# A change to a kernel

A Trainium2 kernel in raw Bass. Each change is traced through the code before it is run; then its result is given, and at the end why.

## The inputs

From the reference program:

~~~python
kernel_name = 'mk_adj_preln_d2_adj_r2_fb5e5c'
~~~

The reference program's inputs, by name, type and shape:

~~~text
x: float32 [128, 64, 256]
adj: float32 [64, 64]
L0_gnn_Wq: float32 [256, 256]
L0_gnn_Wk: float32 [256, 256]
L0_gnn_Wv: float32 [256, 256]
L1_gnn_w3_w: float32 [256, 512]
L1_gnn_w3_b: float32 [256]
L1_gnn_u3_w: float32 [256, 256]
L1_gnn_u3_b: float32 [256]
L1_gnn_w4_w: float32 [256, 512]
L1_gnn_w4_b: float32 [256]
L1_gnn_w5_w: float32 [256, 512]
L1_gnn_w5_b: float32 [256]
L1_gnn_u5_w: float32 [256, 256]
L1_gnn_u5_b: float32 [256]
~~~

## The kernel

This version passes the check below. Parts that the changes do not touch are left out, as marked.

~~~python
import concourse.bass as bass
from concourse import mybir
from contextlib import ExitStack
def gated_graph_kernel(nc, x, adj, adj_t, wq, wk, wv_t, w3_t, b3, u3_t, bu3, w4_t, b4, w5_t, b5,
                       u5_t, bu5, out):
    f32 = mybir.dt.float32
    f32r = mybir.dt.float32r
    ALU = mybir.AluOpType
    ACT = mybir.ActivationFunctionType
    P = 128
    B, N, D = x.shape
    C = D // P
    Q = 4
    T = Q * P
    G = B * N // T
    PAIRS = G // 2
    EPS = 1e-5
    K = 32
# ... lines 19 to 27 stand in the diff
        return TOK_START.index(name) if name in TOK_START else FEA_START.index(name)
    def use_in_round(name, i):
        if name in TOK_ROUND:
            return i * len(TOK_ROUND) + (len(TOK_START) + TOK_ROUND.index(name))
        return i * len(FEA_ROUND) + (len(FEA_START) + FEA_ROUND.index(name))
    def use_in_end(name):
        if name == "final 0":
            return len(TOK_START) + (PAIRS - 1) * len(TOK_ROUND)
        return len(FEA_START) + (PAIRS - 1) * len(FEA_ROUND) + FEA_END.index(name)
    ctx = ExitStack()
    with ctx:
        def sb(name, shape, dt=f32):
# ... lines 40 to 46 stand in the diff
        mask = sb("mask", [P, Q, P])
        ident = sb("ident", [P, P])
        ones = sb("ones", [P, 1])
# ... lines 50 to 55 left out
        x_s = [sb(f"x_s{s}", [P, Q, D]) for s in range(2)]
        resid = [sb(f"resid{s}", [P, Q, D]) for s in range(2)]
        h0 = [sb(f"h0{s}", [P, Q, D]) for s in range(2)]
# ... lines 59 to 61 left out
        h_hi = [sb(f"h_hi{s}", [P, C, T], f32r) for s in range(2)]
        h_lo = [sb(f"h_lo{s}", [P, C, T], f32r) for s in range(2)]
# ... lines 64 to 76 left out
        hx = sb("hx", [P, Q, D])
        hx_back = sb("hx_back", [P, BL, Q, C, K])
        hxT = sb("hxT", [P, C, T])
        hxT_hi = sb("hxT_hi", [P, C, T], f32r)
        hxT_lo = sb("hxT_lo", [P, C, T], f32r)
        q_s = sb("q_s", [P, C, T])
        v_hi = sb("v_hi", [P, Q, D], f32r)
        v_lo = sb("v_lo", [P, Q, D], f32r)
        S = sb("S", [P, Q, P])
        S_hi = sb("S_hi", [P, Q, P], f32r)
        S_lo = sb("S_lo", [P, Q, P], f32r)
# ... lines 88 to 96 left out
        raw = {"w3": r_s, "w4": z_s, "w5": c_s}
# ... lines 98 to 100 left out
        sum4 = o_s[0][:, 2:4, :].rearrange("p a b -> p (a b)")
        sumz = o_s[1][:, 0:2, :].rearrange("p a b -> p (a b)")
        sum5 = o_s[1][:, 2:4, :].rearrange("p a b -> p (a b)")
        gate = ctx.enter_context(nc.psum_tensor("gate", [P, C, T], f32))
        cand = ctx.enter_context(nc.psum_tensor("cand", [P, C, T], f32))
        tok = ctx.enter_context(nc.psum_tensor("tok", [P, Q, D], f32))
        fea = ctx.enter_context(nc.psum_tensor("fea", [P, C, T], f32))
        tokT = tok[:].rearrange("p (c a) d -> p c (a d)", c=C)
        feaS = fea[:, 0, :].rearrange("p (q n) -> p q n", n=P)
        HQ = Q // 2
        hx_trip = nc.dram_tensor("hx_trip", (2, P, Q * D), f32, kind="Internal").ap()
        h0_trip = nc.dram_tensor("h0_trip", (2, P, Q * D), f32, kind="Internal").ap()
        h_trip = nc.dram_tensor("h_trip", (P, Q * D), f32, kind="Internal").ap()
# ... lines 114 to 120 stand in the diff
        sum3_ready = sem("sum3_ready")
        m_full, w_sum, w_hi_ready, w_lo_ready, bias_ready = (
            sem("m_full"), sem("w_sum"), sem("w_hi_ready"), sem("w_lo_ready"), sem("bias_ready"))
        tok_full, fea_full, fea_taken = sem("tok_full"), sem("fea_full"), sem("fea_taken")
        tok_taken = sem("tok_taken")
        h_is_turned, h_out, h_in, t_ready = sem("h_is_turned"), sem("h_out"), sem("h_in"), sem("t_ready")
        final_ready = sem("final_ready")
        norm_full, norm_taken = sem("norm_full"), sem("norm_taken")
        r_full, z_full, c_full = sem("r_full"), sem("z_full"), sem("c_full")
        r_ready, z_ready, c_ready = sem("r_ready"), sem("z_ready"), sem("c_ready")
        rh_ready, rh_hi_ready, rh_lo_ready = sem("rh_ready"), sem("rh_hi_ready"), sem("rh_lo_ready")
        diff_ready, prod_ready, upd_ready = sem("diff_ready"), sem("prod_ready"), sem("upd_ready")
        h_hi_ready, a_hi_ready = sem("h_hi_ready"), sem("a_hi_ready")
        h_lo_ready = sem("h_lo_ready")
        h_new_ready = sem("h_new_ready")
# ... lines 136 to 141 left out
        hx_ready, h0_ready = sem("hx_ready"), sem("h0_ready")
        hxT_hi_ready, v_hi_ready = sem("hxT_hi_ready"), sem("v_hi_ready")
        hx_out, hx_in, hxT_turned, hxT_lo_ready = sem("hx_out"), sem("hx_in"), sem("hxT_turned"), sem("hxT_lo_ready")
        hxT_copied = sem("hxT_copied")
        h0_out, h0_in, h_lo_new = sem("h0_out"), sem("h0_in"), sem("h_lo_new")
        h0_plain = sem("h0_plain")
        S_hi_ready, S_lo_ready = sem("S_hi_ready"), sem("S_lo_ready")
# ... lines 149 to 152 left out
        def graph_pair(q):
            return slice(q * P, (q + 1) * P)
# ... lines 155 to 157 left out
        def _(sp):
            def load_x(g, s):
                sp.dma_start(x_s[s][:], x_g[g]).then_inc(x_in[s], 16)
# ... lines 161 to 172 left out
            def turn_h0(g, s):
                sp.wait_ge(h0_ready, Q * (g + 1))
                sp.dma_start(h0_trip[s], h0_blk[:].rearrange("p q d -> p (q d)")).then_inc(h0_out, 16)
                sp.wait_ge(h0_out, 16 * (g - 1))
                blocks_back(h0_back, h0_trip[s], h0_in)
            def turn_state(w, final_of=None):
                sp.wait_ge(h_is_turned, 2 * w)
                sp.dma_start(h_trip, h_turned[:].rearrange("p a q c f -> p (a q c f)")).then_inc(h_out, 16)
                if final_of is not None:
                    sp.wait_ge(final_ready, final_of + 1)
                sp.wait_ge(h_out, 16 * w + 16)
                blocks_back(h_back, h_trip, h_in)
# ... lines 185 to 210 stand in the diff
                turn_state(6 * i + 1)
                sp.wait_ge(resid_ready, 2 * i + 2)
                load_x(2 * i + 3, 1)
# ... lines 214 to 240 left out
        def _(pool):
# ... lines 242 to 252 left out
            def inverse_norm(taken, count):
                pool.wait_ge(taken, count)
                nc.gpsimd.tensor_tensor(rnorm[:], norm2[:], minus_half[:], ALU.pow).then_inc(rnorm_ready, 1)
            def h0_in_order(g, s):
# ... lines 257 to 259 left out
                for q in range(Q):
                    last = nc.gpsimd.tensor_copy(h0[s][:, q, :].rearrange("p (c b f) -> p c b f", c=C, b=BL),
                                                 h0_b[:, :, :, :, q])
                last.then_inc(h0_plain, 1)
            def keep_resid(g, s, final_of=None):
                pool.wait_ge(h0_ready, Q * (g + 1))
                if final_of is not None:
                    pool.wait_ge(final_ready, final_of + 1)
                pool.wait_ge(fence_done[2], g)
                nc.gpsimd.tensor_tensor(fence[:, 2:3], ones[:], ones[:], ALU.mult).then_inc(fence_done[2], 1)
                nc.gpsimd.tensor_copy(resid[s][:], x_s[s][:]).then_inc(resid_ready, 1)
# ... lines 271 to 291 stand in the diff
                keep_resid(2 * i + 2, 0, 2 * i)
                pool.wait_ge(h_is_turned, 12 * i + 14)
                keep_resid(2 * i + 3, 1, 2 * i + 1)
        @block.tensor
        def _(pe):
            def product(dst, lhs, rhs, start, stop):
                (l_hi, l_lo), (r_hi, r_lo) = lhs, rhs
                nc.tensor.matmul(dst, l_hi, r_hi, start=start, stop=False, skip_group_check=True)
                nc.tensor.matmul(dst, l_hi, r_lo, start=False, stop=False, skip_group_check=True)
                return nc.tensor.matmul(dst, l_lo, r_hi, start=False, stop=stop, skip_group_check=True)
            def weight(n, c, o):
                return W_hi[n][:, c, o * P:(o + 1) * P], W_lo[n][:, c, o * P:(o + 1) * P]
            def linear(dst, n, o, hi, lo, start, stop):
                for c in range(C):
                    last = product(dst, weight(n, c, o), (hi[:, c, :], lo[:, c, :]),
                                   start and c == 0, stop and c == C - 1)
                return last
            def tok_wait(n, b):
                if isinstance(n, int) and n == 0:
                    return
                pe.wait_ge(tok_taken, 2 * n + (b - 1))
            def tok_done(n):
                pe.wait_ge(tok_taken, 2 * n + 2)
            def fea_wait(n, b):
# ... lines 316 to 339 stand in the diff
                            last = product(tok[:, q, :], (hxT_hi[:, c, graph_pair(q)], hxT_lo[:, c, graph_pair(q)]),
                                           (W_hi["v"][:, c, :], W_lo["v"][:, c, :]), c == 0, c == C - 1)
                    last.then_inc(tok_full, 1)
            def scores(n, n_q):
                pe.wait_ge(fea_taken, 2 * n_q + 2)
                fea_wait(n, 0)
                fea_wait(n, 1)
                for q in range(Q):
                    for c in range(C):
                        last = nc.tensor.matmul(feaS[:, q, :], hxT[:, c, graph_pair(q)], q_s[:, c, graph_pair(q)],
                                                start=c == 0, stop=c == C - 1)
                last.then_inc(fea_full, 2)
            def norm_products(dst):
                for b in range(HQ):
                    two = sq[:, 2 * b:2 * b + 2, :].rearrange("p q n -> p (q n)")
                    last = nc.tensor.matmul(dst[:, 2 * b:2 * b + 2], two, of_half[:], start=True, stop=True)
                return last
            def norms_start(g, n_fea):
                pe.wait_ge(sq_ready, g + 1)
                fea_wait(n_fea, 1)
                last = norm_products(fea[:, 1, 0:Q])
# ... lines 361 to 369 stand in the diff
                pe.wait_ge(v_hi_ready, 2 * g + 2)
                tok_done(n_v)
                for b in range(2):
                    tok_wait(n_tok, b)
                    for q in range(HQ * b, HQ * b + HQ):
                        last = product(tok[:, q, :], (S_hi[:, q, :], S_lo[:, q, :]),
                                       (v_hi[:, q, :], v_lo[:, q, :]), True, True)
                    last.then_inc(tok_full, 1)
            def transpose_state(w, o, n):
                pe.wait_ge(upd_ready, 2 * w)
                for b in range(2):
                    tok_wait(n, b)
                    for q in range(HQ * b, HQ * b + HQ):
                        for c in range(C):
                            last = nc.tensor.transpose(tok[:, q, c * P:(c + 1) * P], h[o][:, c, graph_pair(q)], ident[:])
                    last.then_inc(tok_full, 1)
            def adjacency(c, src, n):
                fea_wait(n, c)
                for q in range(Q):
# ... lines 389 to 406 stand in the diff
                    for o in range(C):
                        last = product(gate[:, o, :], weight("w4", c, o), (a_hi[s][:, c, :], a_lo[s][:, c, :]),
                                       False, c == C - 1)
                        if c == C - 1:
# ... lines 411 to 423 stand in the diff
                    if o == 1 and norm is not None:
                        pe.wait_ge(norm_taken, norm)
                    linear(cand[:, o, :], "w5", o, a_hi[s], a_lo[s], True, False)
            def candidate_rh(w, s):
                if isinstance(w, int) and w == 0:
                    pe.wait_ge(w_lo_ready, len(names))
                pe.wait_ge(rh_hi_ready, 2 * w + 2)
                pe.wait_ge(rh_lo_ready, 2 * w + 2)
                for o in range(C):
                    linear(cand[:, o, :], "u5", o, rh_hi, rh_lo, False, True).then_inc(c_full, 1)
            def window(i, k, use, attention=True, new=True):
# ... lines 435 to 437 left out
                elif attention and k == 5:
                    weighted_sum(2 * i + 3, use("sum Y"), use("v Y"))
                if k == 0:
                    pe.wait_ge(h_lo_new, 4 * i + 2)
                elif k == 1:
# ... lines 443 to 450 stand in the diff
                    values(2 * i + 2, use("v X"))
                    scores(use("rel X"), use("q X"))
                elif attention and k == 4:
# ... lines 454 to 470 left out
                if attention and k == 2:
                    norms(2 * i + 2, w)
                elif attention and k == 4:
                    norms(2 * i + 3, w)
# ... lines 475 to 514 stand in the diff
                for k in (1, 2, 3, 4, 5):
                    window(i, k, lambda name: use_in_round(name, i))
                window(i + 1, 0, lambda name: use_in_round(name, i))
# ... lines 518 to 522 left out
        def _(act):
            def copy(dst, src):
                return nc.scalar.activation(dst, src, ACT.Copy)
            def tok_wait(n, b):
# ... lines 527 to 534 stand in the diff
                dst, done = (hx, hx_ready) if n == 0 else (h0[s], h0_ready)
                dst_b = hx_b if n == 0 else h0_b
                for q in range(Q):
                    out, src = dst[:, q, :], x_s[s][:, q, :]
                    if in_blocks:
                        out = dst_b[:, :, :, :, q]
# ... lines 541 to 562 stand in the diff
            def split_state(w, o):
                for c in range(C):
                    act.wait_ge(upd_ready, 2 * w + (c - 1))
                    copy(h_hi[o][:, c, :], h[o][:, c, :]).then_inc(h_hi_ready, 1)
            def take_back(w):
                act.wait_ge(h_in, 16 * BL * w)
                for c in range(C):
                    copy(t_s[:, :, c * P:(c + 1) * P].rearrange("p q (b f) -> p q b f", b=BL),
                         h_back[:, :, :, c, :].rearrange("p b q f -> p q b f")).then_inc(t_ready, 1)
# ... lines 572 to 581 stand in the diff
                    copy(h_hi[s][:, c, :], h[s][:, c, :]).then_inc(h_hi_ready, 1)
            def reset_sigmoid(w):
                for c in range(C):
# ... lines 585 to 598 left out
            def candidate_tanh(w):
                for c in range(C):
                    act.wait_ge(c_full, 2 * w + (c + 1))
                    nc.scalar.activation(c_s[:, c, :], cand[:, c, :], ACT.Tanh,
                                         bias=b_c[:, c:c + 1]).then_inc(c_ready, 1)
            def window(i, k, use, attention=True, new=True):
# ... lines 605 to 628 left out
                else:
                    update_sigmoid(w)
                    if k in (1, 2, 4):
# ... lines 632 to 641 stand in the diff
                    split_a(o, 1, use("adj %d" % k))
            n = use_in_start
# ... lines 644 to 679 stand in the diff
                window(i + 1, 0, lambda name: use_in_round(name, i))
            for k in (1, 2, 3, 4):
                window(PAIRS - 1, k, use_in_end, attention=False)
            window(PAIRS - 1, 5, use_in_end, attention=False, new=False)
        @block.vector
        def _(dve):
            def sub(dst, a, b):
                return nc.vector.tensor_tensor(dst, a, b, ALU.subtract)
            def tok_wait(n, b):
                dve.wait_ge(tok_full, 2 * n + (b + 1))
            def fea_wait(n, b):
                dve.wait_ge(fea_full, 2 * n + (b + 1))
            def split_weight(n, name, src):
                dve.wait_ge(w_hi_ready, n)
                sub(W_lo[name][:].rearrange("p c n -> p (c n)"), src,
                    W_hi[name][:].rearrange("p c n -> p (c n)")).then_inc(w_lo_ready, 1)
            def statistics(n, g, s, at):
                if n == 0:
# ... lines 698 to 705 stand in the diff
                for q in range(Q):
                    nc.vector.bn_aggr(mv[n][:, q, :], bn[n][:, q, :]).then_inc(mv_ready[n], 1)
                dve.wait_ge(mv_ready[n], Q * (g + 1))
                nc.vector.tensor_scalar(vare[n][:], mv[n][:, :, 1], EPS, None, ALU.add).then_inc(vare_ready[n], 1)
            def shifts(n, g):
# ... lines 711 to 722 stand in the diff
                dve.wait_ge(hx_in, 16 * BL * (g - 1))
                for c in range(C):
                    turn(hxT, hx_back[:, :, :, c, :], c).then_inc(hxT_turned, 1)
            def split_hx(g):
# ... lines 727 to 738 stand in the diff
                    sub(v_lo[:, part, :], tok[:, part, :], v_hi[:, part, :]).then_inc(tok_taken, 1)
            def mask_scores(n):
                fea_wait(n, 1)
                nc.vector.tensor_tensor(S[:], feaS, mask[:], ALU.mult).then_inc(fea_taken, 2)
            def split_S(g):
                dve.wait_ge(S_hi_ready, g + 1)
                sub(S_lo[:], S[:], S_hi[:]).then_inc(S_lo_ready, 1)
            def norms_by_token(src):
                for e in range(2):
                    for a in range(2):
                        last = nc.vector.tensor_copy(norm2[half(e), :].rearrange("p (b a) -> p b a", a=2)[:, :, a],
                                                     src[half(a), :].rearrange("p (b e) -> p b e", e=2)[:, :, e])
                return last
            def take_norm_start(n):
                fea_wait(n, 1)
                norms_by_token(fea[:, 1, 0:Q]).then_inc(fea_taken, 2)
            def take_norm(count):
                dve.wait_ge(norm_full, count)
                norms_by_token(cand[:, 1, 0:Q]).then_inc(norm_taken, 1)
# ... lines 758 to 765 left out
            def split_state(w, o):
                for c in range(C):
                    dve.wait_ge(h_hi_ready, 2 * w + (c + 3))
                    sub(h_lo[o][:, c, :], h[o][:, c, :], h_hi[o][:, c, :]).then_inc(h_lo_ready, 1)
            def split_a(v, s, c):
                dve.wait_ge(a_hi_ready, 2 * v + (c + 1))
                sub(a_lo[s][:, c, :], fea[:, c, :], a_hi[s][:, c, :]).then_inc(fea_taken, 1)
            def turn_h0(g, s):
                dve.wait_ge(h0_in, 16 * BL * (g - 1))
                for c in range(C):
                    turn(h[s], h0_back[:, :, :, c, :], c).then_inc(h_new_ready, 1)
            def split_new(v, s):
# ... lines 778 to 788 stand in the diff
                for b in range(2):
                    part = slice(HQ * b, HQ * b + HQ)
                    tok_wait(n, b)
                    nc.vector.tensor_tensor(o_s[s][:, part, :], tok[:, part, :], resid[s][:, part, :],
                                            ALU.add).then_inc(tok_taken, 1)
# ... lines 794 to 830 left out
            def split_rh(w):
                for c in range(C):
                    dve.wait_ge(rh_hi_ready, 2 * w + (c + 1))
                    sub(rh_lo[:, c, :], rh[:, c, :], rh_hi[:, c, :]).then_inc(rh_lo_ready, 1)
            def window(i, k, use, attention=True, new=True):
# ... lines 836 to 844 stand in the diff
                    dve.wait_ge(h_new_ready, 4 * i + 4)
                    reset_state(w, s)
                    if attention:
# ... lines 848 to 907 left out
                else:
                    final(2 * i - 2, 0, w - 1, i - 1)
                    dve.wait_ge(h_new_ready, 4 * i + 2)
# ... lines 911 to 916 left out
            n = use_in_start
            dve.sem_inc(h_lo_new, 4)
# ... lines 919 to 973 stand in the diff
                    window(i, k, lambda name: use_in_round(name, i))
                window(i + 1, 0, lambda name: use_in_round(name, i))
# ... lines 976 to 1005 left out
~~~

## The check

Each version is built for the chip and then run in the instruction-level simulator with its race detector on. The run must end, and the outputs must be finite and agree with the reference within bounds. A version can fail by a data race, a semaphore race, a deadlock, NaN or inf, wrong values, a read of memory that it has not written, or a refusal by the build. The simulator fills memory that was never written with NaN and refuses most reads of bytes that still belong to an earlier tile.

## Change 1, to the kernel above

~~~diff
--- before.py
+++ after.py
@@ -19,9 +19,9 @@
     BL = P // K
     x_g = x.rearrange("b n d -> (b n) d").rearrange("(g q p) d -> g p q d", q=Q, p=P)
     out_g = out.rearrange("b n d -> (b n) d").rearrange("(g q p) d -> g p q d", q=Q, p=P)
-    TOK_START = ["split x 0", "v 0", "split x 1", "sum 0", "v 1", "new first", "sum 1", "new 0"]
+    TOK_START = ["split x 0", "v 0", "sum 0", "v 1", "sum 1", "new 0"]
     TOK_ROUND = ["v X", "sum X", "v Y", "sum Y"]
-    FEA_START = ["q 0", "rel 0", "norm 0", "q 1", "rel 1", "adj first", "norm 1", "adj 0"]
+    FEA_START = ["q 0", "rel 0", "norm 0", "q 1", "rel 1", "adj first", "adj 0"]
     FEA_ROUND = ["adj 1", "q X", "rel X", "adj 2", "adj 3", "q Y", "rel Y", "adj 4", "adj 5", "adj 0"]
     FEA_END = ["adj 1", "adj 2", "adj 3", "adj 4"]
     def use_in_start(name):
@@ -40,7 +40,7 @@
             return ctx.enter_context(nc.sbuf_tensor(name, shape, dt))
         def sem(name):
             return ctx.enter_context(nc.semaphore(name))
-        names = ("m", "v", "u3", "w4", "wz", "w5", "u5")
+        names = ("m", "v", "u3", "w4", "w5", "wz", "u5")
         W_hi = {n: sb(f"W_hi_{n}", [P, C, D], f32r) for n in names}
         W_lo = {n: sb(f"W_lo_{n}", [P, C, D], f32r) for n in names}
         adjT = sb("adjT", [P, P])
@@ -114,7 +114,10 @@
         def blocks(t):
             return t[:].rearrange("p q d -> p (q d)").rearrange("p (b q c f) -> p c b f q", b=BL, q=Q, c=C)
         hx_b, h0_b = blocks(hx), blocks(h0_blk)
-        attn_w_in, adj_in, gate_w_in, bias_in = sem("attn_w_in"), sem("adj_in"), sem("gate_w_in"), sem("bias_in")
+        x_first = [sem("x_first0"), sem("x_first1")]
+        qk_in, v_w_in, mask_in, adj_in, bias_in = sem("qk_in"), sem("v_w_in"), sem("mask_in"), sem("adj_in"), sem("bias_in")
+        gate_w_in = {n: sem(f"{n}_in") for n in ("w4", "u3", "w5", "w3", "u5")}
+        m_hi_ready, turned_full, turned_taken = sem("m_hi_ready"), sem("turned_full"), sem("turned_taken")
         x_in = [sem("x_in0"), sem("x_in1")]
         stored = [sem("stored0"), sem("stored1")]
         const_zero, const_ready = sem("const_zero"), sem("const_ready")
@@ -185,26 +188,36 @@
             for s in range(2):
                 sp.sem_inc(stored[s], 16)
             sp.sem_inc(h_out, 16)
-            load_x(0, 0)
+            sp.sem_inc(x_in[0], 16)
+            for b in range(2):
+                part = slice(HQ * b, HQ * b + HQ)
+                sp.dma_start(x_s[0][:, part, :], x_g[0][:, part, :]).then_inc(x_first[b], 16)
             sp.dma_start(raw["q"].rearrange("p (c n) -> p c n", c=C),
-                         wq.rearrange("(c p) n -> p c n", p=P)).then_inc(attn_w_in, 16)
+                         wq.rearrange("(c p) n -> p c n", p=P)).then_inc(qk_in, 16)
             sp.dma_start(raw["k"].rearrange("p (c n) -> p c n", c=C),
-                         wk.rearrange("(c p) n -> p c n", p=P)).then_inc(attn_w_in, 16)
+                         wk.rearrange("(c p) n -> p c n", p=P)).then_inc(qk_in, 16)
+            load_x(1, 1)
             sp.dma_start(raw["v"].rearrange("p (c n) -> p c n", c=C),
-                         wv_t.rearrange("(c p) n -> p c n", p=P)).then_inc(attn_w_in, 16)
-            load_x(1, 1)
+                         wv_t.rearrange("(c p) n -> p c n", p=P)).then_inc(v_w_in, 16)
+            def load_w(name, src):
+                sp.dma_start(raw[name][:].rearrange("p a (c n) -> p (a c) n", n=D),
+                             src.rearrange("(c p) n -> p c n", p=P)).then_inc(gate_w_in[name], 16)
+            def load_u(name, src):
+                sp.dma_start(raw[name].rearrange("p (c n) -> p c n", c=C),
+                             src.rearrange("(c p) n -> p c n", p=P)).then_inc(gate_w_in[name], 16)
+            load_w("w4", w4_t)
+            load_u("u3", u3_t)
             sp.wait_ge(const_zero, 1)
             for e in range(2):
                 part = slice(e * N, (e + 1) * N)
+                for q in range(Q):
+                    sp.dma_start(mask[part, q, part], adj).then_inc(mask_in, 16)
+            load_w("w5", w5_t)
+            load_w("w3", w3_t)
+            for e in range(2):
+                part = slice(e * N, (e + 1) * N)
                 sp.dma_start(adjT[part, part], adj_t).then_inc(adj_in, 16)
-                for q in range(Q):
-                    sp.dma_start(mask[part, q, part], adj).then_inc(adj_in, 16)
-            for name, src in (("w4", w4_t), ("w3", w3_t), ("w5", w5_t)):
-                sp.dma_start(raw[name][:].rearrange("p a (c n) -> p (a c) n", n=D),
-                             src.rearrange("(c p) n -> p c n", p=P)).then_inc(gate_w_in, 16)
-            for name, src in (("u3", u3_t), ("u5", u5_t)):
-                sp.dma_start(raw[name].rearrange("p (c n) -> p c n", c=C),
-                             src.rearrange("(c p) n -> p c n", p=P)).then_inc(gate_w_in, 16)
+            load_u("u5", u5_t)
             for n, src in enumerate((b3, bu3, b4, b5, bu5)):
                 sp.dma_start(b_in[:, n, :], src).then_inc(bias_in, 16)
             def round_of(i, more=True):
@@ -271,21 +284,22 @@
             nc.gpsimd.tensor_tensor(fence[:, 4:5], ones[:], ones[:], ALU.mult).then_inc(fence_done[3], 1)
             n = use_in_start
             inverse_std(0, 0)
+            pool.wait_ge(hx_ready, Q)
             inverse_std(0, 1)
             inverse_norm(fea_taken, 2 * n("norm 0") + 2)
             inverse_std(1, 0)
-            inverse_norm(fea_taken, 2 * n("norm 1") + 2)
+            inverse_norm(norm_taken, 1)
             keep_resid(0, 0)
             inverse_std(1, 1)
             keep_resid(1, 1)
             with pool.Fori(0, PAIRS - 1) as i:
                 inverse_std(0, 2 * i + 2)
                 inverse_std(0, 2 * i + 3)
-                inverse_norm(norm_taken, 2 * i + 1)
+                inverse_norm(norm_taken, 2 * i + 2)
                 inverse_std(1, 2 * i + 2)
                 pool.wait_ge(h_is_turned, 12 * i + 8)
                 h0_in_order(2 * i + 2, 0)
-                inverse_norm(norm_taken, 2 * i + 2)
+                inverse_norm(norm_taken, 2 * i + 3)
                 inverse_std(1, 2 * i + 3)
                 pool.wait_ge(h_is_turned, 12 * i + 12)
                 h0_in_order(2 * i + 3, 1)
@@ -316,24 +330,36 @@
                 if isinstance(n, int) and n == 0:
                     return
                 pe.wait_ge(fea_taken, 2 * n + (b - 1))
-            def transpose_hx(g, n):
-                pe.wait_ge(hx_ready, Q * (g + 1))
-                for c in range(C):
-                    tok_wait(n, c)
-                    for q in range(Q):
-                        last = nc.tensor.transpose(tokT[:, c, graph_pair(q)], hx[:, q, c * P:(c + 1) * P], ident[:])
-                    last.then_inc(tok_full, 1)
-            def queries(g, n, n_hx=None):
+            def transpose_hx(g, dst, full):
+                for q in range(Q):
+                    pe.wait_ge(hx_ready, Q * g + q + 1)
+                    for c in range(C):
+                        last = nc.tensor.transpose(dst[:, c, graph_pair(q)], hx[:, q, c * P:(c + 1) * P], ident[:])
+                        if q == Q - 1:
+                            last.then_inc(full, 1)
+            def queries_start(g, n, lo_ready):
+                for o in range(C):
+                    fea_wait(n, o)
+                    for c in range(C):
+                        pe.wait_ge(hxT_hi_ready, 2 * g + (c + 1))
+                        nc.tensor.matmul(fea[:, o, :], weight("m", c, o)[0], hxT_hi[:, c, :], start=c == 0, stop=False,
+                                         skip_group_check=True)
+                    for c in range(C):
+                        nc.tensor.matmul(fea[:, o, :], weight("m", c, o)[1], hxT_hi[:, c, :], start=False, stop=False,
+                                         skip_group_check=True)
+                    for c in range(C):
+                        pe.wait_ge(lo_ready, c + 1)
+                        last = nc.tensor.matmul(fea[:, o, :], weight("m", c, o)[0], hxT_lo[:, c, :], start=False,
+                                                stop=c == C - 1, skip_group_check=True)
+                    last.then_inc(fea_full, 1)
+            def queries(g, n):
                 pe.wait_ge(hxT_hi_ready, 2 * g + 2)
-                if n_hx is not None:
-                    tok_done(n_hx)
-                else:
-                    pe.wait_ge(hxT_lo_ready, 2 * g - 2)
+                pe.wait_ge(hxT_lo_ready, 2 * g - 2)
                 for c in range(C):
                     fea_wait(n, c)
                     linear(fea[:, c, :], "m", c, hxT_hi, hxT_lo, True, True).then_inc(fea_full, 1)
-            def values(g, n):
-                for b in range(2):
+            def values(g, n, halves=(0, 1)):
+                for b in halves:
                     tok_wait(n, b)
                     for q in range(HQ * b, HQ * b + HQ):
                         for c in range(C):
@@ -361,9 +387,22 @@
                 last.then_inc(fea_full, 2)
             def norms(g, w):
                 pe.wait_ge(sq_ready, g + 1)
-                pe.wait_ge(c_ready, 2 * w + 2)
+                if isinstance(w, int) and w == 0:
+                    pe.wait_ge(turned_taken, 4)
+                else:
+                    pe.wait_ge(c_ready, 2 * w + 2)
                 last = norm_products(cand[:, 1, 0:Q])
                 last.then_inc(norm_full, 1)
+            def weighted_sum_start(g, n_tok):
+                pe.wait_ge(S_hi_ready, g + 1)
+                pe.wait_ge(S_lo_ready, g + 1)
+                for b in range(2):
+                    pe.wait_ge(v_hi_ready, 2 * g + (b + 1))
+                    tok_wait(n_tok, b)
+                    for q in range(HQ * b, HQ * b + HQ):
+                        last = product(tok[:, q, :], (S_hi[:, q, :], S_lo[:, q, :]),
+                                       (v_hi[:, q, :], v_lo[:, q, :]), True, True)
+                    last.then_inc(tok_full, 1)
             def weighted_sum(g, n_tok, n_v):
                 pe.wait_ge(S_hi_ready, g + 1)
                 pe.wait_ge(S_lo_ready, g + 1)
@@ -389,18 +428,26 @@
                     last = nc.tensor.matmul(fea[:, c, graph_pair(q)], src[:, q, c * P:(c + 1) * P], adjT[:],
                                             start=True, stop=True)
                 last.then_inc(fea_full, 1)
-            def transpose_new(g, s, n):
-                for c in range(C):
-                    tok_wait(n, c)
-                    for q in range(Q):
-                        last = nc.tensor.transpose(tokT[:, c, graph_pair(q)], h0[s][:, q, c * P:(c + 1) * P], ident[:])
-                    last.then_inc(tok_full, 1)
-            def reset_gate(w, s, n_a):
+            def transpose_new(g, s, dst, full):
+                for q in range(Q):
+                    pe.wait_ge(h0_ready, Q * g + q + 1)
+                    for c in range(C):
+                        last = nc.tensor.transpose(dst[:, c, graph_pair(q)], h0[s][:, q, c * P:(c + 1) * P], ident[:])
+                        if q == Q - 1:
+                            last.then_inc(full, 1)
+            def reset_gate_h_start():
+                pe.wait_ge(h_hi_ready, 2)
+                pe.wait_ge(w_lo_ready, 3)
+                for o in range(C):
+                    for c in range(C):
+                        pe.wait_ge(turned_taken, c + 3)
+                        product(gate[:, o, :], weight("u3", c, o), (h_hi[0][:, c, :], h_lo[0][:, c, :]), c == 0, False)
+            def reset_gate_h(w, s):
                 pe.wait_ge(h_hi_ready, 2 * w + 2)
                 for o in range(C):
-                    if not (isinstance(w, int) and w == 0):
-                        pe.wait_ge(z_ready, 2 * w + (o - 1))
+                    pe.wait_ge(z_ready, 2 * w + (o - 1))
                     linear(gate[:, o, :], "u3", o, h_hi[s], h_lo[s], True, False)
+            def reset_gate_a(w, s, n_a):
                 for c in range(C):
                     pe.wait_ge(a_hi_ready, 2 * w + (c + 1))
                     pe.wait_ge(fea_taken, 2 * n_a + (c + 1))
@@ -411,13 +458,13 @@
                             last.then_inc(r_full, 1)
             def update_gate(w, s):
                 if isinstance(w, int) and w == 0:
-                    pe.wait_ge(w_lo_ready, 5)
+                    pe.wait_ge(w_lo_ready, 6)
                 for o in range(C):
                     pe.wait_ge(r_ready, 2 * w + (o + 1))
                     linear(gate[:, o, :], "wz", o, a_hi[s], a_lo[s], False, True).then_inc(z_full, 1)
             def candidate_a(w, s, norm=None):
                 if isinstance(w, int) and w == 0:
-                    pe.wait_ge(w_lo_ready, 6)
+                    pe.wait_ge(w_lo_ready, 5)
                 for o in range(C):
                     if not (isinstance(w, int) and w == 0):
                         pe.wait_ge(c_ready, 2 * w + (o - 1))
@@ -443,8 +490,9 @@
                     pe.wait_ge(h_lo_new, 4 * i + 4)
                 else:
                     pe.wait_ge(h_lo_ready, 8 * i + 2 * (k - 1))
-                reset_gate(w, s, use("adj %d" % (k - 1)) if k > 1 else use_in_round("adj 0" if k else "adj 5", i - 1))
-                candidate_a(w, s, 2 * i + (k - 1) // 2 if attention and k in (3, 5) else None)
+                reset_gate_h(w, s)
+                reset_gate_a(w, s, use("adj %d" % (k - 1)) if k > 1 else use_in_round("adj 0" if k else "adj 5", i - 1))
+                candidate_a(w, s, 2 * i + (k + 1) // 2 if attention and k in (3, 5) else None)
                 update_gate(w, s)
                 if attention and k == 2:
                     queries(2 * i + 2, use("q X"))
@@ -475,40 +523,43 @@
             pe.wait_ge(const_ready, 1)
             for _ in range(16):
                 nc.tensor.matmul(cand[:, 0, 0:P], ident[:], ident[:], start=True, stop=True)
-            pe.wait_ge(attn_w_in, 48)
+            pe.wait_ge(qk_in, 32)
             for c in range(C):
                 for e in range(C):
                     last = nc.tensor.matmul(gate[:, 0, c * D:(c + 1) * D], raw["q"][:, e * D + c * P:e * D + (c + 1) * P],
                                             raw["k"][:, e * D:(e + 1) * D], start=e == 0, stop=e == C - 1)
             last.then_inc(m_full, 1)
             n = use_in_start
-            transpose_hx(0, n("split x 0"))
+            transpose_hx(0, tokT, tok_full)
             pe.wait_ge(w_lo_ready, 1)
-            queries(0, n("q 0"), n("split x 0"))
+            queries_start(0, n("q 0"), tok_taken)
             pe.wait_ge(w_lo_ready, 2)
-            values(0, n("v 0"))
+            pe.wait_ge(hxT_copied, 2)
+            values(0, n("v 0"), (0,))
             scores(n("rel 0"), n("q 0"))
-            transpose_hx(1, n("split x 1"))
+            values(0, n("v 0"), (1,))
             norms_start(0, n("norm 0"))
-            weighted_sum(0, n("sum 0"), n("v 0"))
-            queries(1, n("q 1"), n("split x 1"))
+            transpose_hx(1, cand, turned_full)
+            weighted_sum_start(0, n("sum 0"))
+            queries_start(1, n("q 1"), turned_taken)
             values(1, n("v 1"))
+            pe.wait_ge(hxT_copied, 4)
             scores(n("rel 1"), n("q 1"))
-            pe.wait_ge(h0_ready, Q)
-            transpose_new(0, 0, n("new first"))
+            transpose_new(0, 0, cand, turned_full)
+            pe.wait_ge(adj_in, 32)
             adjacency(0, h0[0], n("adj first"))
             adjacency(1, h0[0], n("adj first"))
+            reset_gate_h_start()
+            norms(1, 0)
+            weighted_sum_start(1, n("sum 1"))
             pe.wait_ge(w_lo_ready, 4)
-            norms_start(1, n("norm 1"))
-            weighted_sum(1, n("sum 1"), n("v 1"))
-            tok_done(n("new first"))
-            reset_gate(0, 0, n("adj first"))
+            reset_gate_a(0, 0, n("adj first"))
+            candidate_a(0, 0, 1)
             update_gate(0, 0)
-            candidate_a(0, 0)
-            pe.wait_ge(h0_ready, 2 * Q)
-            transpose_new(1, 1, n("new 0"))
+            tok_done(n("sum 1"))
+            transpose_new(1, 1, tokT, tok_full)
+            candidate_rh(0, 0)
             adjacency(0, h0[1], n("adj 0"))
-            candidate_rh(0, 0)
             adjacency(1, h0[1], n("adj 0"))
             tok_done(n("new 0"))
             with pe.Fori(0, PAIRS - 1) as i:
@@ -527,8 +578,8 @@
                 act.wait_ge(tok_full, 2 * n + (b + 1))
             def fea_wait(n, b):
                 act.wait_ge(fea_full, 2 * n + (b + 1))
-            def split_weight(n, name, src):
-                act.wait_ge(w_sum, n)
+            def split_weight(done, n, name, src):
+                act.wait_ge(done, n)
                 copy(W_hi[name][:].rearrange("p c n -> p (c n)"), src).then_inc(w_hi_ready, 1)
             def normalise(n, g, s, in_blocks=False):
                 act.wait_ge(shift_ready[n], g + 1)
@@ -541,22 +592,26 @@
                         src = src.rearrange("p (c b f) -> p c b f", c=C, b=BL)
                     nc.scalar.activation(out, src, ACT.Relu, bias=shift[n][:, q:q + 1],
                                          scale=rstd[n][:, q:q + 1]).then_inc(done, 1)
-            def split_hx_start(n):
-                for c in range(C):
-                    tok_wait(n, c)
-                    copy(hxT[:, c, :], tokT[:, c, :]).then_inc(hxT_copied, 1)
-                    copy(hxT_hi[:, c, :], tokT[:, c, :]).then_inc(hxT_hi_ready, 1)
+            def split_hx_start(src, full, taken):
+                for c in range(C):
+                    act.wait_ge(full, c + 1)
+                    copy(hxT_hi[:, c, :], src[:, c, :]).then_inc(hxT_hi_ready, 1)
+                for c in range(C):
+                    act.wait_ge(taken, c + 1)
+                    copy(hxT[:, c, :], src[:, c, :]).then_inc(hxT_copied, 1)
             def split_hx(g):
                 for c in range(C):
                     act.wait_ge(hxT_turned, 2 * g + (c - 3))
                     copy(hxT_hi[:, c, :], hxT[:, c, :]).then_inc(hxT_hi_ready, 1)
-            def split_v(n):
-                for b in range(2):
+            def split_v(n, halves=(0, 1)):
+                for b in halves:
                     tok_wait(n, b)
                     copy(v_hi[:, HQ * b:HQ * b + HQ, :], tok[:, HQ * b:HQ * b + HQ, :]).then_inc(v_hi_ready, 1)
-            def split_S(n):
+            def round_S(n):
                 act.wait_ge(fea_taken, 2 * n + 2)
                 copy(S_hi[:], S[:]).then_inc(S_hi_ready, 1)
+            def square_S(n):
+                act.wait_ge(fea_taken, 2 * n + 2)
                 for e in range(2):
                     last = nc.scalar.activation(sq[half(e), :, :], S[half(e), :, half(e)], ACT.Square)
                 last.then_inc(sq_ready, 1)
@@ -572,10 +627,10 @@
             def split_a(s, c, n):
                 fea_wait(n, c)
                 copy(a_hi[s][:, c, :], fea[:, c, :]).then_inc(a_hi_ready, 1)
-            def split_new_start(s, n):
-                for c in range(C):
-                    tok_wait(n, c)
-                    copy(h_hi[s][:, c, :], tokT[:, c, :]).then_inc(h_hi_ready, 1)
+            def split_new_start(s, src, full, count):
+                for c in range(C):
+                    act.wait_ge(full, count + (c + 1))
+                    copy(h_hi[s][:, c, :], src[:, c, :]).then_inc(h_hi_ready, 1)
             def split_new(g, s):
                 for c in range(C):
                     act.wait_ge(h_new_ready, 2 * g + (c + 1))
@@ -632,10 +687,12 @@
                         take_back(w)
                 if attention and k == 2:
                     split_v(use("v X"))
-                    split_S(use("rel X"))
+                    round_S(use("rel X"))
+                    square_S(use("rel X"))
                 elif attention and k == 4:
                     split_v(use("v Y"))
-                    split_S(use("rel Y"))
+                    round_S(use("rel Y"))
+                    square_S(use("rel Y"))
                 candidate_tanh(w)
                 if k != 5 or new:
                     split_a(o, 0, use("adj %d" % k))
@@ -644,36 +701,36 @@
             act.wait_ge(const_zero, 2)
             nc.scalar.activation(fence[:, 3:4], ones[:], ACT.Sigmoid)
             normalise(0, 0, 0)
-            act.wait_ge(m_full, 1)
-            split_weight(0, "m", gate[:, 0, :])
-            split_hx_start(n("split x 0"))
-            act.wait_ge(attn_w_in, 48)
-            split_weight(0, "v", raw["v"])
+            split_hx_start(tokT, tok_full, tok_taken)
+            split_weight(v_w_in, 16, "v", raw["v"])
             normalise(0, 1, 1)
-            split_v(n("v 0"))
-            split_S(n("rel 0"))
-            split_hx_start(n("split x 1"))
-            act.wait_ge(gate_w_in, 16 * 5)
-            split_weight(0, "u3", raw["u3"])
-            split_weight(1, "w4", sum4)
+            split_v(n("v 0"), (0,))
+            split_weight(gate_w_in["u3"], 16, "u3", raw["u3"])
+            split_weight(w_sum, 1, "w4", sum4)
+            square_S(n("rel 0"))
+            round_S(n("rel 0"))
+            split_v(n("v 0"), (1,))
+            split_hx_start(cand, turned_full, turned_taken)
+            split_weight(w_sum, 2, "w5", sum5)
+            split_v(n("v 1"), (0,))
             normalise(1, 0, 0)
-            split_v(n("v 1"))
-            split_new_start(0, n("new first"))
-            split_S(n("rel 1"))
+            split_new_start(0, cand, turned_full, 2)
+            split_v(n("v 1"), (1,))
+            square_S(n("rel 1"))
             split_a(0, 0, n("adj first"))
             split_a(0, 1, n("adj first"))
-            split_weight(2, "wz", sumz)
+            round_S(n("rel 1"))
+            split_weight(w_sum, 3, "wz", sumz)
+            split_weight(gate_w_in["u5"], 16, "u5", raw["u5"])
             act.wait_ge(bias_ready, 3)
-            split_weight(3, "w5", sum5)
-            split_weight(0, "u5", raw["u5"])
             reset_sigmoid(0)
             split_rh(0)
             normalise(1, 1, 1)
+            split_new_start(1, tokT, tok_full, 2 * n("new 0"))
             update_sigmoid(0)
-            split_new_start(1, n("new 0"))
+            candidate_tanh(0)
             split_a(1, 0, n("adj 0"))
             split_a(1, 1, n("adj 0"))
-            candidate_tanh(0)
             with act.Fori(0, PAIRS - 1) as i:
                 for k in (1, 2, 3, 4, 5):
                     window(i, k, lambda name: use_in_round(name, i))
@@ -698,8 +755,12 @@
                     dve.wait_ge(x_in[s], 16 * at)
                 else:
                     dve.wait_ge(tok_taken, 2 * at + 2)
-                for q in range(Q):
+                stats_part(n, s, range(Q))
+                stats_end(n, g)
+            def stats_part(n, s, quarters):
+                for q in quarters:
                     nc.vector.bn_stats(bn[n][:, q, :], x_s[s][:, q, :]).then_inc(bn_ready[n], 1)
+            def stats_end(n, g):
                 dve.wait_ge(bn_ready[n], Q * (g + 1))
                 dve.wait_ge(fence_done[n], g)
                 nc.vector.memset(fence[:, n:n + 1], 0.0).then_inc(fence_done[n], 1)
@@ -711,12 +772,11 @@
                 dve.wait_ge(rstd_ready[n], g + 1)
                 nc.vector.scalar_tensor_tensor(shift[n][:], mv[n][:, :, 0], -1.0, rstd[n][:],
                                                ALU.mult, ALU.mult).then_inc(shift_ready[n], 1)
-            def split_hx_start(g, n):
-                for c in range(C):
-                    tok_wait(n, c)
-                    dve.wait_ge(hxT_copied, 2 * g + (c + 1))
+            def split_hx_start(g, src, full, taken):
+                for c in range(C):
+                    dve.wait_ge(full, c + 1)
                     dve.wait_ge(hxT_hi_ready, 2 * g + (c + 1))
-                    sub(hxT_lo[:, c, :], tokT[:, c, :], hxT_hi[:, c, :]).then_inc(tok_taken, 1)
+                    sub(hxT_lo[:, c, :], src[:, c, :], hxT_hi[:, c, :]).then_inc(taken, 1)
             def turn(dst, back, c):
                 return nc.vector.transpose(dst[:, c, :].rearrange("p (q a t) -> p a q t", q=Q, a=BL), back)
             def turn_hx(g):
@@ -727,12 +787,12 @@
                 for c in range(C):
                     dve.wait_ge(hxT_hi_ready, 2 * g + (c + 1))
                     sub(hxT_lo[:, c, :], hxT[:, c, :], hxT_hi[:, c, :]).then_inc(hxT_lo_ready, 1)
-            def take_q(n):
-                for c in range(C):
+            def take_q(n, parts=(0, 1)):
+                for c in parts:
                     fea_wait(n, c)
                     nc.vector.tensor_copy(q_s[:, c, :], fea[:, c, :]).then_inc(fea_taken, 1)
-            def split_v(g, n):
-                for b in range(2):
+            def split_v(g, n, halves=(0, 1)):
+                for b in halves:
                     part = slice(HQ * b, HQ * b + HQ)
                     tok_wait(n, b)
                     dve.wait_ge(v_hi_ready, 2 * g + (b + 1))
@@ -778,11 +838,12 @@
                 for c in range(C):
                     dve.wait_ge(h_hi_ready, 2 * v + (c + 1))
                     sub(h_lo[s][:, c, :], h[s][:, c, :], h_hi[s][:, c, :]).then_inc(h_lo_new, 1)
-            def take_new_start(v, s, n):
-                for c in range(C):
+            def take_new_start(v, s, src, full, count, taken):
+                for c in range(C):
+                    dve.wait_ge(full, count + (c + 1))
                     dve.wait_ge(h_hi_ready, 2 * v + (c + 1))
-                    nc.vector.tensor_copy(h[s][:, c, :], tokT[:, c, :]).then_inc(h_new_ready, 1)
-                    sub(h_lo[s][:, c, :], tokT[:, c, :], h_hi[s][:, c, :]).then_inc(tok_taken, 1)
+                    nc.vector.tensor_copy(h[s][:, c, :], src[:, c, :]).then_inc(h_new_ready, 1)
+                    sub(h_lo[s][:, c, :], src[:, c, :], h_hi[s][:, c, :]).then_inc(taken, 1)
             def add_resid(g, s, n, stores):
                 dve.wait_ge(resid_ready, g + 1)
                 dve.wait_ge(stored[s], stores * 16 + 16)
@@ -836,9 +897,9 @@
                 w, s, o = 6 * i + k, k % 2, 1 - k % 2
                 update(w, o, s)
                 if attention and k == 3:
-                    take_norm(2 * i + 1)
+                    take_norm(2 * i + 2)
                 elif attention and k == 5:
-                    take_norm(2 * i + 2)
+                    take_norm(2 * i + 3)
                 if k == 1:
                     if attention:
                         statistics(0, 2 * i + 2, 0, i + 2)
@@ -919,55 +980,69 @@
             for e in range(2):
                 for a in range(2):
                     nc.vector.memset(of_half[half(a), e:e + 1], 1.0 if a == e else 0.0)
-            statistics(0, 0, 0, 1)
+            for b in range(2):
+                dve.wait_ge(x_first[b], 16)
+                stats_part(0, 0, range(HQ * b, HQ * b + HQ))
+            stats_end(0, 0)
             shifts(0, 0)
+            dve.wait_ge(x_in[1], 16)
+            stats_part(0, 1, range(HQ))
             dve.wait_ge(m_full, 1)
-            split_weight(1, "m", gate[:, 0, :])
-            split_hx_start(0, n("split x 0"))
-            split_weight(2, "v", raw["v"])
-            statistics(0, 1, 1, 1)
+            nc.vector.tensor_copy(W_hi["m"][:].rearrange("p c n -> p (c n)"), gate[:, 0, :]).then_inc(m_hi_ready, 1)
+            dve.wait_ge(m_hi_ready, 1)
+            sub(W_lo["m"][:].rearrange("p c n -> p (c n)"), gate[:, 0, :],
+                W_hi["m"][:].rearrange("p c n -> p (c n)")).then_inc(w_lo_ready, 1)
+            stats_part(0, 1, range(HQ, Q))
+            split_hx_start(0, tokT, tok_full, tok_taken)
+            stats_end(0, 1)
+            take_q(n("q 0"), (0,))
+            split_weight(1, "v", raw["v"])
             shifts(0, 1)
-            take_q(n("q 0"))
-            split_v(0, n("v 0"))
-            dve.wait_ge(adj_in, 16 * 2 * (1 + Q))
+            take_q(n("q 0"), (1,))
+            dve.wait_ge(gate_w_in["w4"], 16)
+            nc.vector.tensor_tensor(sum4, raw["w4"][:, 0, :], raw["w4"][:, 1, :], ALU.add).then_inc(w_sum, 1)
+            split_v(0, n("v 0"), (0,))
+            split_weight(2, "u3", raw["u3"])
+            dve.wait_ge(mask_in, 16 * 2 * Q)
             mask_scores(n("rel 0"))
+            split_weight(3, "w4", sum4)
+            take_norm_start(n("norm 0"))
             split_S(0)
-            split_hx_start(1, n("split x 1"))
-            take_norm_start(n("norm 0"))
-            dve.wait_ge(gate_w_in, 16 * 5)
-            nc.vector.tensor_tensor(sum4, raw["w4"][:, 0, :], raw["w4"][:, 1, :], ALU.add).then_inc(w_sum, 1)
+            split_v(0, n("v 0"), (1,))
+            split_hx_start(1, cand, turned_full, turned_taken)
+            dve.wait_ge(gate_w_in["w5"], 16)
+            nc.vector.tensor_tensor(sum5, raw["w5"][:, 0, :], raw["w5"][:, 1, :], ALU.add).then_inc(w_sum, 1)
             add_attention(0, 0, n("sum 0"))
             statistics(1, 0, 0, n("sum 0"))
-            split_weight(3, "u3", raw["u3"])
+            take_q(n("q 1"))
             shifts(1, 0)
-            take_q(n("q 1"))
-            split_weight(4, "w4", sum4)
+            split_v(1, n("v 1"), (0,))
+            dve.wait_ge(gate_w_in["w3"], 16)
             nc.vector.tensor_tensor(sumz, raw["w3"][:, 0, :], raw["w3"][:, 1, :], ALU.add).then_inc(sum3_ready, 1)
             dve.wait_ge(w_sum, 1)
             dve.wait_ge(sum3_ready, 1)
             sub(sumz, sumz, sum4).then_inc(w_sum, 1)
-            split_v(1, n("v 1"))
             mask_scores(n("rel 1"))
-            take_new_start(0, 0, n("new first"))
-            split_S(1)
+            take_new_start(0, 0, cand, turned_full, 2, turned_taken)
+            split_v(1, n("v 1"), (1,))
             split_a(0, 0, 0)
             split_a(0, 0, 1)
-            nc.vector.tensor_tensor(sum5, raw["w5"][:, 0, :], raw["w5"][:, 1, :], ALU.add).then_inc(w_sum, 1)
+            take_norm(1)
+            split_S(1)
+            split_weight(4, "w5", sum5)
             dve.wait_ge(bias_in, 16 * 5)
             for dst, (m1, m2) in ((b_r, (2, 1)), (b_z, (0, 1)), (b_c, (3, 4))):
                 nc.vector.tensor_tensor(dst[:], b_in[:, m1, :], b_in[:, m2, :], ALU.add).then_inc(bias_ready, 1)
             split_weight(5, "wz", sumz)
-            take_norm_start(n("norm 1"))
-            split_weight(6, "w5", sum5)
             add_attention(1, 1, n("sum 1"))
             statistics(1, 1, 1, n("sum 1"))
-            split_weight(7, "u5", raw["u5"])
+            split_weight(6, "u5", raw["u5"])
             dve.wait_ge(w_lo_ready, len(names))
             dve.wait_ge(h_new_ready, 2)
             reset_state(0, 0)
             shifts(1, 1)
             split_rh(0)
-            take_new_start(1, 1, n("new 0"))
+            take_new_start(1, 1, tokT, tok_full, 2 * n("new 0"), tok_taken)
             kept_part(0, 0)
             with dve.Fori(0, PAIRS - 1) as i:
                 for k in (1, 2, 3, 4, 5):
~~~

### Trace

1. Hunks in order.
- TOK_START drops to 6 names and FEA_START to 7. "w5" moves before "wz".
- New semaphores: x_first, qk_in, v_w_in, mask_in, five gate_w_in, m_hi_ready, turned_full, turned_taken.
- SP splits load 0 by halves and reorders the loads.
- Pool gains `pool.wait_ge(hx_ready, Q)` and shifts its norm_taken counts by one.
- PE sends `transpose_hx(1)` and `transpose_new(0)` into cand, moves the second norm to cand bank 1, and splits reset_gate.
- ACT and DVE get matching helpers and new prologue orders. The W_hi["m"] copy moves to DVE.

2. Weight counts. "m" no longer touches w_hi_ready, so ACT's order gives v=1, u3=2, w4=3, w5=4, wz=5, u5=6. DVE calls `split_weight` with 1 v, 2 u3, 3 w4, 4 w5, 5 wz, 6 u5. w_lo_ready becomes m 1, v 2, u3 3, w4 4, w5 5, wz 6, u5 7. PE waits 1, 2, 3, 4, 5 (candidate_a), 6 (update_gate) and 7. All match.

3. w_sum: sum4 gives 1, sum5 gives 2, sumz gives 3. ACT waits 1, 2 and 3 for w4, w5 and wz. For "m", DVE writes W_hi, waits `m_hi_ready, 1`, then subtracts. The same-engine read-after-write is fenced.

4. Loads. x_s[0] halves are guarded by x_first[b]. `sp.sem_inc(x_in[0], 16)` keeps the loop's 16*(i+2)=32 valid. The mask takes 8 DMAs, and `16 * 2 * Q`=128. adjT takes 2, and PE waits `adj_in, 32`. raw q/k: 32. v, u3 and u5 are awaited by ACT, and DVE follows through w_hi_ready. w4, w5 and w3 are awaited by DVE. Every read has a wait.

5. First transposes in tok. tok_full reaches 1 and 2. ACT copies bank c to hxT_hi; DVE waits `hxT_hi_ready` c+1 and subtracts; ACT's hxT copy waits taken c+1. The two never read one bank together. Could `values(0, (0,))` overwrite tok bank 0 under ACT's hxT copy? Its tok_wait only needs 1, but `pe.wait_ge(hxT_copied, 2)` stands before it and closes that.

6. hx and rstd reuse. Pool's second inverse_std waits hx_ready 4, so ACT has finished reading rstd[0], and shift[0] follows rstd_ready 2. ACT writes hx again after seeing tok_full 2, when all eight transposes are complete. DVE's early `stats_part(0, 1, range(HQ))` rewrites bn[0] after DVE's own `dve.wait_ge(mv_ready[n], Q * (g + 1))` behind bn_aggr, and no other engine is shown reading bn.

7. fea counts. q 0 takes 2, rel 0 goes to 4, norm 0 to 6, q 1 to 8, rel 1 to 10, adj first to 12. PE waits: scores 2; norms_start 4; queries_start(1) 5 and 6; scores(1) 8; adjacency 9 and 10. The 9 is met only by 10, since mask_scores adds 2. reset_gate_a waits 11 and 12, and adj 0 (index 6) waits 11 and 12. In the loop, "adj 0" for i-1 is -10+7+9=6, which agrees.

8. tok counts. split 2, v 0 to 4, sum 0 to 6, v 1 to 8, sum 1 to 10, new 0 to 12. weighted_sum_start(0) waits 3 and 4, values(1) 5 and 6, sum 1 7 and 8, `tok_done(n("sum 1"))` 10. take_new_start(1) waits tok_full 11 and 12 through count 10. Consistent.

9. cand reuse. transpose_hx(1) makes turned_full 1 and 2; DVE makes turned_taken 1 and 2. ACT still reads cand for hxT after that. Does transpose_new(0) collide? `pe.wait_ge(hxT_copied, 4)` before scores(1) stands ahead of it. It then makes turned_full 3 and 4, ACT rounds to h_hi[0], and DVE follows h_hi_ready and makes turned_taken 3 and 4. norms(1, 0) waits `turned_taken, 4`, which also implies ACT's reads are done.

10. hxT_hi, hxT_lo and hxT are rewritten for graph 1 only after turned_full. PE's values(0) and scores(0) come earlier, and matmuls complete in order on TensorE. q_s, S, sq and v_hi are reused the same way, behind a later fea_full, fea_taken or tok_full. Before S is overwritten, DVE has waited S_hi_ready 1, and ACT's square comes before its round on ACT's strict FIFO.

11. Accumulation. Gate banks: reset_gate_h_start uses start at c==0 per bank, then reset_gate_a and wz add with start False. No matmul touches gate in between. The Trainium skill's PSUM page says a start clears its whole 2 KiB bank, so norms in cand bank 1 matters: candidate_a restarts that bank after `norm_taken, 1`. queries_start keeps one start per bank.

12. Norm counts. norm_full and norm_taken: 1 in the prologue, then 2i+2 and 2i+3. take_norm and Pool use these, and candidate_a gives (k+1)//2 = 2 and 3 for k=3 and 5. The norm2 rewrite relies on add_attention's wait, whose body is left out; its place before take_norm is unchanged in kind.

13. Deadlock check.
- DVE's split 3 needs ACT's w4, which needs w_sum 1, issued earlier on DVE. ACT's square needs mask_scores, which precedes split 3.
- DVE's take_norm_start needs PE's norms_start, which needs ACT's square. values half 1 before it needs only tok_taken 2.
- DVE's take_norm(1) needs norms(1, 0), which needs sq_ready 2. ACT's square comes before its split_a calls. norms precedes weighted_sum on PE, so it does not need S_lo 2.
- ACT's reset_sigmoid needs r_full, which needs w_lo 4. ACT's split_rh needs DVE's reset_state, which needs w_lo 7 from ACT's u5, already issued.
- ACT's normalise(1,1,1) needs shifts(1,1), placed after reset_state but before DVE's split_rh; no cycle. candidate_rh needs rh_lo 2, which DVE issues before its wait on tok_full 11.

14. Pool's rewrite of rstd[1] for graph 1 is behind keep_resid(0,0), which waits h0_ready 4. reset_gate_h drops the w==0 case, and is reached only from windows with w ≥ 1.

15. Aliases of raw q, k, v, u3 and u5 are left out. DVE now writes q_s half 0 before reading raw["v"]; no printed line places them together. sum4 stays live for sumz, and no printed DVE write to o_s[0] falls between.

16. Weighing. No fault emerges. The riskiest access is the reuse of cand for transpose_new while ACT copies hxT from it, closed by `pe.wait_ge(hxT_copied, 4)`. The remaining doubt is the unseen aliases. A pass is expected.

Verdict before the run: it passes the check (chance of passing: 82 in 100).

### Result

The version passed the check. It also gave the right result on a Trainium2 chip.

## Why change 1 passed

A near version failed with a data race:

~~~text
PsumBankConflict: PSUM bank conflict (core 0): DVE READ(tok) and the earlier Activation READ(tok) both use PSUM bank 4, partitions 0-31, and nothing orders them: the earlier instruction is Activation instruction #8 and engine DVE is only synchronized with Activation instructions through #6.
Prior Instruction I-2167 : ACT Activation out=[dt.float32@hxT_set:[[1024, 128], [1, 512]]] in=[dt.float32@tok_set:[[1024, 128], [1, 512]], 0, 1, 0] func=ActivationFunctionType.Copy  update:S[hxT_copied]++1
[cut]
~~~

From that version to this one:

~~~diff
--- before.py
+++ after.py
@@ -593,9 +593,10 @@
                     nc.scalar.activation(out, src, ACT.Relu, bias=shift[n][:, q:q + 1],
                                          scale=rstd[n][:, q:q + 1]).then_inc(done, 1)
-            def split_hx_start(src, full):
+            def split_hx_start(src, full, taken):
                 for c in range(C):
                     act.wait_ge(full, c + 1)
                     copy(hxT_hi[:, c, :], src[:, c, :]).then_inc(hxT_hi_ready, 1)
                 for c in range(C):
+                    act.wait_ge(taken, c + 1)
                     copy(hxT[:, c, :], src[:, c, :]).then_inc(hxT_copied, 1)
             def split_hx(g):
@@ -701,5 +702,5 @@
             nc.scalar.activation(fence[:, 3:4], ones[:], ACT.Sigmoid)
             normalise(0, 0, 0)
-            split_hx_start(tokT, tok_full)
+            split_hx_start(tokT, tok_full, tok_taken)
             split_weight(v_w_in, 16, "v", raw["v"])
             normalise(0, 1, 1)
@@ -710,5 +711,5 @@
             round_S(n("rel 0"))
             split_v(n("v 0"), (1,))
-            split_hx_start(cand, turned_full)
+            split_hx_start(cand, turned_full, turned_taken)
             split_weight(w_sum, 2, "w5", sum5)
             split_v(n("v 1"), (0,))
@@ -841,6 +842,6 @@
                 for c in range(C):
                     dve.wait_ge(full, count + (c + 1))
+                    dve.wait_ge(h_hi_ready, 2 * v + (c + 1))
                     nc.vector.tensor_copy(h[s][:, c, :], src[:, c, :]).then_inc(h_new_ready, 1)
-                    dve.wait_ge(h_hi_ready, 2 * v + (c + 1))
                     sub(h_lo[s][:, c, :], src[:, c, :], h_hi[s][:, c, :]).then_inc(taken, 1)
             def add_resid(g, s, n, stores):
~~~

The easiest place to break is `split_hx_start`. ACT and DVE both read the transposed hx from the same PSUM banks: ACT twice per bank (into `hxT_hi` and `hxT`), DVE once. Two reads by different engines collide too.

Here ACT rounds bank c, and DVE waits `hxT_hi_ready` at c+1 before `sub(hxT_lo...)`. That increments `taken`, and ACT's plain copy stands behind `act.wait_ge(taken, c + 1)`. The turns are ACT, DVE, ACT.

The near version lacks that wait. Once `hxT_hi_ready` is 1, DVE may read tok's first bank while ACT, two rounding copies done, starts the unguarded copy. The message names this copy (`update:S[hxT_copied]++1`) against a DVE read of tok in bank 4. The DVE instruction is not printed; likely it is the `sub` for c = 0.

In `take_new_start` the `h_hi_ready` wait now also stands before DVE's first read of `src`. Without it, `tensor_copy` could meet ACT's rounding copy; no run shows that pair, nor the cand pair.

The rule is in the message and the PSUM page of the Trainium skill: two engines on one bank and quadrant need an order, reads against reads included.

The trace in hindsight. The forecast was right. Step 5 decided it: "ACT's hxT copy waits taken c+1. The two never read one bank together." That is the pair the near version's message reports. Step 9 covers the same helper on cand, where `turned_taken` must be 1 and 2, and the new state, where "DVE follows h_hi_ready". 

Recounted: tok ends at 12 and fea at 12 before "adj 0"; `w_lo_ready` runs from m 1 to u5 7; the norm waits are 1, then 2i+2 and 2i+3.

Step 16 ranked the reuse of cand behind `hxT_copied` 4 as riskiest; the wait that the near run tests is the one in step 5. Step 12 (the body of `add_attention`) and step 15 (the raw aliases) rested on left-out lines. The pass settles both doubts for this check.

To carry over. When a change lets ACT and DVE both read a transposed result from PSUM, list every read of each bank by either engine and find the wait that orders each cross-engine pair, reads against reads included. Check the second read by the same engine as well as the first.
